# A change to a kernel

A Trainium2 kernel in raw Bass. Each change is traced through the code before it is run; then its result is given, and at the end why.

## The inputs

From the reference program:

~~~python
kernel_name = 'mk_gps_d1_gnn_r16_641b1f'
~~~

The reference program's inputs, by name, type and shape:

~~~text
x: float32 [3125, 256]
src: int32 [50000]
dst: int32 [50000]
L0_gnn_w1: float32 [256, 256]
L0_gnn_b1: float32 [256]
L0_gnn_w2: float32 [256, 256]
L0_gnn_b2: float32 [256]
L0_mix_Wqkv: float32 [768, 256]
L0_mix_bqkv: float32 [768]
L0_mix_Wproj: float32 [256, 256]
L0_mix_bproj: float32 [256]
L0_mix_temperature: float32 [1, 8, 1, 1]
L0_ffn_gate_w: float32 [256, 16]
L0_ffn_gate_b: float32 [16]
L0_ffn_w1: float32 [16, 256, 512]
L0_ffn_b1: float32 [16, 512]
L0_ffn_w2: float32 [16, 512, 256]
L0_ffn_b2: float32 [16, 256]
L0_ffn_gamma: float32 [256]
L0_ffn_beta: float32 [256]
~~~

## The kernel

This version passes the check below. Parts that the changes do not touch are left out, as marked.

~~~python
import numpy as np
import concourse.bass as bass
from concourse import mybir
from contextlib import ExitStack
F32 = mybir.dt.float32
F16 = mybir.dt.float16
BF16 = mybir.dt.bfloat16
I32 = mybir.dt.int32
I16 = mybir.dt.int16
U32 = mybir.dt.uint32
ALU = mybir.AluOpType
ACT = mybir.ActivationFunctionType
AX = mybir.AxisListType
N, D, E = 3125, 256, 50000
P, T = 125, 25
G = 5
EC = E // P
SLOT = 128
EARLY = 160
# ... lines 20 to 26 left out
GB = 8
SETS = 3
NBATCH = NQ // GB
H, DH = 8, 32
CH = 2 * P
CHUNKS = T // 2 + 1
# ... lines 33 to 44 left out
        self.tensor, self.at, self.end = tensor, start, end
    def take(self, shape, dt=F32, parts=128):
        size = int(np.prod(shape))
        words = size if dt in (F32, I32, U32) else (size + 1) // 2
        view = self.tensor[0:parts, self.at:self.at + words]
        self.at += words
        assert self.end is None or self.at <= self.end, (self.at, self.end)
        if dt is not F32:
            view = view.bitcast(dt)
        if len(shape) == 2:
            view = view.rearrange("p (a b) -> p a b", a=shape[0])
        if len(shape) == 3:
            view = view.rearrange("p (a b c) -> p a b c", a=shape[0], b=shape[1])
        return view
class Chain:
    def __init__(self, eng, sem):
        self.eng, self.sem, self.base, self.n = eng, sem, 0, 0
    def add(self, ins):
        ins.then_inc(self.sem, 1)
        self.n += 1
    def wait(self):
        self.eng.wait_ge(self.sem, self.base + self.n)
    def enter(self, i, first, per):
        self.start, self.per = self.base + self.n, per
        self.base, self.n = self.start + (i - first) * per, 0
# ... lines 70 to 72 left out
class Semaphores:
    def __init__(self, sem):
# ... lines 75 to 123 left out
        self.agg_add = sem("agg_add")
# ... lines 125 to 132 left out
        self.v_row_ok = sem("v_row_ok")
        self.diag_mm = sem("diag_mm")
        self.pairs_ok = sem("pairs_ok")
        self.head_mm = sem("head_mm")
        self.bias_ok = sem("bias_ok")
        self.kvT_ok = sem("kvT_ok")
# ... lines 139 to 150 stand in the diff
        self.den_terms_ok = sem("den_terms_ok")
        self.den_mm = sem("den_mm")
        self.den_rcp_ok = sem("den_rcp_ok")
        self.sel_mm = sem("sel_mm")
        self.q_pairs_ok = sem("q_pairs_ok")
        self.y_ld_mm = sem("y_ld_mm")
        self.y_mm = sem("y_mm")
        self.mix_ok = sem("mix_ok")
        self.proj_mm = sem("proj_mm")
        self.x_ok = sem("x_ok")
# ... lines 161 to 199 left out
def program(nc, x, src, dst, gnn_w1, gnn_b1, gnn_w2, gnn_b2, Wqkv, bqkv, Wproj, bproj, temperature,
            gate_w, gate_b, ffn_w1, ffn_b1, ffn_w2, ffn_b2, gamma, beta, out):
    ctx = ExitStack()
    with ctx:
        def sb(name, words):
            return ctx.enter_context(nc.sbuf_tensor(name, [128, words], F32))
        def sem(name):
            return ctx.enter_context(nc.semaphore(name))
# ... lines 208 to 214 left out
        ident = const.take([128])
        ident_h = const.take([128], BF16)
# ... lines 217 to 224 left out
        sel = const.take([4, 128], BF16)
# ... lines 226 to 263 left out
        c.at = max(c.at, edges_at + 4 * P)
# ... lines 265 to 273 left out
        wprojT = m.take([2, D])
# ... lines 275 to 278 left out
        sel_f = m.take([4, 128])
        selT = m.take([4, 128])
        a_neg = m.take([2, 128])
# ... lines 282 to 333 left out
        after = b.at
        b.at = sorting
# ... lines 336 to 343 left out
        b.at = sort_end = max(after, b.at)
        norm = b.take([T, 2 * H], parts=P)
# ... lines 346 to 356 left out
        msgs = [big[:, 3 * D * k + D:3 * D * k + 2 * D] for k in range(SETS * GB)]
        hot_src = big[:, 0:SETS * GB * 3 * D].rearrange("p (a k c) -> p a k c", a=SETS, k=GB)[:, :, :, 2 * D:2 * D + 128]
        kv = b.take([2, 4, 128])
        kv_lin = b.take([2, 128])
        kv_diag = b.take([2, 128])
        gram = b.take([2, 128])
        k_total = b.take([2])
        v_total = b.take([2])
        head_block = b.take([128])
        den_const = b.take([128], BF16, parts=1)
        den_ones = b.take([CH], BF16, parts=1)
        bucket_pack = b.take([NQ // 4], parts=1)
        bucket_words = b.take([NQ // 4], I32, parts=1)
        q_lin = b.take([2, CH])
        q_sq = b.take([2, CH])
        den_terms = b.take([2, CH])
        den_rcp = b.take([2, CH])
        assert b.at <= sort_end
        b = Region(big, features, NX * 2048)
        pairs = b.take([H, 512], parts=P)
        kd = b.take([2, H, 48], parts=P)
        k_v_rows = b.take([2, 2, 257], parts=P)
        k_sq = b.take([2, 128], parts=P)
# ... lines 380 to 391 stand in the diff
        diag_ps = [bank[2][:, 257:385], bank[3][:, 257:385]]
        sort_ps = bank[1][:, 0:NQ]
        ranks = bank[1][0:P, 0:EC]
        key_bank = [bank[0], bank[4]]
# ... lines 396 to 402 stand in the diff
        moe_rows = nc.dram_tensor("moe_rows", (2 * N + 2 * SLOT, D), F32).ap()
        tiled = lambda rows: rows.rearrange("(p t) c -> p t c", t=T)
        s = Semaphores(sem)
        m_out = [sem(f"m_out{j}") for j in range(G)]
        msgs_in = [sem(f"msgs_in{k}") for k in range(SETS * GB // 2)]
        tok_in = [sem(f"tok_in{k}") for k in range(4)]
# ... lines 409 to 411 left out
        block = ctx.enter_context(nc.Block())
# ... lines 413 to 424 left out
        def at(t, tiles):
            return isinstance(t, int) and t in tiles
        def batch_set(n, trips=None):
            if trips is None:
                return n, n % SETS, n // SETS + 1
            return n + trips * 12, n % SETS, n // SETS + 1 + trips * (12 // SETS)
        def chunks_by_three(eng, chunk):
            chunk(1, 1, None)
            with eng.Fori(0, (CHUNKS - 4) // 3) as i:
# ... lines 434 to 443 left out
        def _(sp):
            xt = tiled(x)
            def load_x(g):
                for lo, hi in ((0, 112), (112, P)):
                    sp.dma_start(x_sb[lo:hi, G * g:G * g + G, :], xt[lo:hi, G * g:G * g + G, :]).then_inc(s.x_in, 16)
            load_x(0)
            sp.dma_start(raw_w[:, 0:6, :], Wqkv.rearrange("(k p) c -> p k c", p=128)).then_inc(s.raw_in, 16)
            sp.wait_ge(s.bias_zero, 1)
            for view, dram in SMALL:
                sp.dma_start(view, dram).then_inc(s.bias_in, 16)
            sp.dma_start(w1_sb, gnn_w1.rearrange("(k p) f -> p k f", p=128)).then_inc(s.gnn_in, 16)
            sp.dma_start(raw_w[:, 6:8, :], Wproj.rearrange("(k p) c -> p k c", p=128)).then_inc(s.proj_in, 16)
            sp.dma_start(w2_sb, gnn_w2.rearrange("(k p) f -> p k f", p=128)).then_inc(s.gnn_in, 16)
            sp.dma_start(src_i, src.rearrange("(p e) -> p e", e=EC)).then_inc(s.edges_in, 16)
            sp.dma_start(dst_i, dst.rearrange("(p e) -> p e", e=EC)).then_inc(s.edges_in, 16)
            for g in range(1, T // G):
                sp.wait_ge(s.x_in, 32 * g)
                load_x(g)
            for view, dram in EXTRA:
                sp.dma_start(view, dram).then_inc(s.extra_in, 16)
            with sp.Fori(0, T // G) as g:
                for j in range(G):
                    sp.wait_ge(s.m_evac, g * G + j + 1)
                    sp.dma_start(tiled(msg_rows)[:, bass.ds(g * G + j, 1), :].rearrange("p a c -> p (a c)"),
                                 m_rows[:, j, :]).then_inc(m_out[j], 16)
            sp.dma_start(gate_w_sb, gate_w.rearrange("(k p) e -> p k e", p=128)).then_inc(s.gate_in, 16)
            sp.dma_start(gate_b_bc, gate_b.partition_broadcast(P)).then_inc(s.gate_in, 16)
            def load_expert(e):
                sp.dma_start(experts[:, e, 0:1024].rearrange("p (k f) -> p k f", k=2),
                             ffn_w1[e].rearrange("(k p) f -> p k f", p=128)).then_inc(s.w_in, 16)
                sp.dma_start(experts[:, e, 1024:2048].rearrange("p (c h) -> p c h", c=4),
# ... lines 475 to 481 stand in the diff
            sp.wait_ge(s.agg_add, NBATCH * GB)
            for i, e in enumerate([e for e in range(NX) if e not in early]):
                if i:
                    sp.wait_ge(s.x2_add, 3 * i // 2)
                load_expert(e)
            sp.wait_ge(s.route_mm, 3)
            sp.dma_start(b2_x, ffn_b2.partition_broadcast(128)).then_inc(s.late_in, 16)
            sp.dma_start(gamma_bc, gamma.partition_broadcast(P)).then_inc(s.late_in, 16)
            sp.dma_start(beta_bc, beta.partition_broadcast(P)).then_inc(s.late_in, 16)
            for k in range(2):
                sp.wait_ge(y_out[k], 16 * (NT // 2))
            for g in range(T // G):
                rows = slice(G * g, G * g + G)
                for view, dram in ((pick0, moe_rows[0:N]), (pick1, moe_rows[N:2 * N]), (own, xn2_rows)):
                    for lo, hi in ((0, 112), (112, P)):
                        sp.dma_start(view[lo:hi, rows, :], tiled(dram)[lo:hi, rows, :]).then_inc(fin_in[g], 16)
            for g in range(T // G):
                rows = slice(G * g, G * g + G)
                sp.wait_ge(s.fin_ok, (G - len(VECTOR_ADDS)) * (g + 1))
                sp.wait_ge(s.fin_ok_too, len(VECTOR_ADDS) * (g + 1))
                for lo, hi in ((0, 112), (112, P)):
                    sp.dma_start(tiled(out)[lo:hi, rows, :], pick0[lo:hi, rows, :]).then_inc(s.stored, 16)
            sp.wait_ge(s.stored, 32 * (T // G))
        @block.gpsimd
        def _(pool):
# ... lines 507 to 509 left out
            zero(ident)
# ... lines 511 to 515 left out
            chain.add(pool.memset(pair_w, 0.5 / N))
# ... lines 517 to 522 left out
            pool.affine_select(out=ident, in_=ident, compare_op=ALU.not_equal, fill=1.0, base=0,
# ... lines 524 to 534 left out
            alone(pool.memset(pair_w[96:128, 3:4], 0.25 / N))
            pool.tensor_copy(ident_h, ident).then_inc(s.consts, 1)
# ... lines 537 to 547 left out
            pool.tensor_copy(sel.rearrange("p a b -> p (a b)"), selw).then_inc(s.preps, 1)
# ... lines 549 to 578 left out
            pool.tensor_copy(sel_f, sel).then_inc(s.mix_const_ok, 1)
            def k_features(t, turn):
# ... lines 581 to 589 left out
                pool.tensor_tensor(k[:, :, DH:48], heads[:, :, 0:16], by.broadcast_to([P, H, 16]), ALU.mult).then_inc(s.kd_ok, 1)
                pool.wait_ge(s.kd_ok, t + 1)
                for h in range(5):
                    if h % 4 == 0 and not at(t, (0,)):
                        pool.wait_ge(s.head_mm, t * 2 + h // 4 - 1)
                    pool.tensor_tensor(pairs[:, h, :].rearrange("p (d i) -> p d i", i=DH),
                                       k[:, h, 0:DH].unsqueeze(1).broadcast_to([P, 16, DH]),
                                       windows(k[:, h, 1:DH + 1], 16, 1), ALU.mult).then_inc(s.pairs_ok, 1)
# ... lines 598 to 601 left out
            pool.tensor_copy(head_block.rearrange("p (h e) -> p h e", h=4),
                             head_mask.unsqueeze(2).broadcast_to([128, 4, DH])).then_inc(s.mix_const_ok, 1)
            for n in range(NQ):
                slot = n % (SETS * GB)
                if n >= SETS * GB:
                    pool.wait_ge(s.agg_mm, n - (SETS * GB - 1))
                pool.indirect_dma_start(msgs[slot], None, msg_rows,
                                        bass.IndirectOffsetOnAxis(edge_idx[:, n:n + 1], 0)).then_inc(msgs_in[slot // 2], 16)
            pool.wait_ge(s.agg_add, NBATCH * GB)
# ... lines 611 to 648 left out
        def _(act):
# ... lines 650 to 654 left out
            def evac_xnT(g, j):
                t = g * G + j
                act.wait_ge(s.xnT_mm, t + 1)
                act.activation(xnT[:, j, :, :], bview(0, 2, P), ACT.Copy).then_inc(s.xnT_ready, 1)
            def squares(t):
# ... lines 660 to 663 left out
                act.activation(sq, qkv[:, bass.ds(t, 1), 0:2 * D].rearrange("p a c -> p (a c)"), ACT.Square).then_inc(s.sq_ok, 1)
            def norm_roots(lo, hi):
                act.wait_ge(s.norm_part, hi)
                act.activation(norm[:, lo:hi, 0:H], norm[:, lo:hi, 0:H], ACT.Sqrt, scale=SCALE2)
                act.activation(norm[:, lo:hi, H:2 * H], norm[:, lo:hi, H:2 * H], ACT.Sqrt).then_inc(s.norm_root, 1)
# ... lines 669 to 685 left out
            def early(t, *picks):
                first = T - EARLY // 16
# ... lines 688 to 695 left out
            def front(g, rows_follow):
                for j in range(G):
# ... lines 698 to 713 left out
                    for half in range(2):
                        last = act.activation(qkv[:, bass.ds(t, 1), 384 * half:384 * half + 384].rearrange("p a c -> p (a c)"),
                                              bank[5 + half][0:P, 0:384], ACT.Copy)
# ... lines 717 to 721 left out
                    act.activation(m_rows[:, j, :], bank[4][0:P, 0:D], ACT.Copy).then_inc(s.m_evac, 1)
# ... lines 723 to 732 left out
            for k in range(4):
                act.wait_ge(s.wT_mm, k + 1)
                got = bview(4 + k, 4, 128)
                if k < 3:
                    for i in range(2):
                        last = act.activation(wqkvT[:, :, (2 * k + i) * 128:(2 * k + i + 1) * 128],
                                              got[:, 2 * i:2 * i + 2, :], ACT.Copy)
                else:
                    for i in range(2):
                        last = act.activation(wprojT[:, :, i * 128:(i + 1) * 128], got[:, 2 * i:2 * i + 2, :], ACT.Copy)
# ... lines 743 to 752 left out
            def k_rows(t, turn):
# ... lines 754 to 756 left out
                act.activation(kd_ps[turn], kd[:, turn, 5:8, :], ACT.Copy).then_inc(s.kd_ps_ok, 1)
                if not at(t, (0, 1)):
                    act.wait_ge(s.diag_mm, t - 1)
                act.activation(k_v_rows[:, turn, :, 0:128].rearrange("p g (h d) -> p g h d", h=4),
                               kd[:, turn, :, 0:DH].rearrange("p (g h) d -> p g h d", g=2), ACT.Copy).then_inc(s.k_row_ok, 1)
                if not at(t, (0, 1)):
                    act.wait_ge(s.head_mm, t * 2 - 2)
                act.activation(k_v_rows[:, turn, :, 128:256],
                               qkv[:, bass.ds(t, 1), 2 * D:3 * D].rearrange("p a (g c) -> p (a g) c", g=2),
                               ACT.Copy).then_inc(s.v_row_ok, 1)
            def k_squares(t, turn):
# ... lines 768 to 770 left out
                act.activation(k_sq, k_v_rows[:, turn, :, 0:128], ACT.Square).then_inc(s.k_sq_ok, 1)
# ... lines 772 to 779 left out
                k_squares(t, turn)
                if not at(t, (T - 1,)):
                    value_columns(t)
            act.wait_ge(s.sort_key_ok, 1)
            act.wait_ge(s.sort_rows_ok, 4)
# ... lines 785 to 851 stand in the diff
                q_chunk(u, 2, 2)
            q_chunk(CHUNKS - 2, 2, 1)
            q_chunk(CHUNKS - 1, 1, 0)
            def xn2T_of(g, turn, j):
                t = g * G + j
# ... lines 857 to 859 left out
                act.activation(xn2T[:, (turn + j) % 2, :, :], bview(3 + (turn + j) % 2, 2, P), ACT.Copy).then_inc(s.xn2T_ok, 1)
            def node_columns(t):
# ... lines 862 to 864 left out
                act.activation(nodeT[:, t % 2, :, :], bview(7, 2, P), ACT.Copy).then_inc(s.nodeT_ok, 1)
            def second_pass(g, turn):
                for j in range(G):
# ... lines 868 to 874 left out
                    for k in range(2):
                        last = act.activation(hT2[:, slot, k, :], bview(slot, 2, P)[:, k, :], ACT.Relu, bias=gnn_b1T[:, k:k + 1])
# ... lines 877 to 887 left out
            act.activation(b1T, bank[7][:, 0:NX * 4], ACT.Copy).then_inc(s.act_route_ok, 1)
# ... lines 889 to 894 left out
            def relu_tile(i, j, expert):
# ... lines 896 to 900 left out
                for c in range(4):
                    last = act.activation(hidT[:, j % 2, c, :], bview(2 + j % 2, 4, 128)[:, c, :], ACT.Relu,
# ... lines 903 to 921 left out
        def _(dve):
# ... lines 923 to 938 left out
            def normalise(lo, hi):
                for t in range(lo, hi):
                    dve.tensor_scalar(node[:, t, :], x_sb[:, t, :], mv[:, t, 0:1], rstd[:, t:t + 1],
                                      ALU.subtract, ALU.mult).then_inc(s.xn_ready, 1)
            def split_bias():
                dve.wait_ge(s.bias_in, 16 * len(SMALL))
                rows = bias_bc[0:96, :]
# ... lines 946 to 950 left out
                dve.tensor_copy(bias_parts[64:96, :], rows[64:96, :]).then_inc(s.bias_split, 1)
# ... lines 952 to 991 left out
            half = (SLOT - 1) / 2.0
# ... lines 993 to 999 left out
            dve.tensor_scalar(n_col, n_col, MAGIC, None, ALU.subtract).then_inc(s.sort_rows_ok, 1)
# ... lines 1001 to 1016 left out
            def columns(first, place, count, per, on_act):
                for c in range(count):
                    hot_q, hot_d = col_hot[(place + c) % RING]
                    col = lambda a: a[:, bass.ds(first + c, 1)]
                    if not (isinstance(first, int) and first + c < RING):
                        dve.wait_ge(s.col_mm, first + c - (RING - 1))
# ... lines 1023 to 1026 left out
            def norms(lo, hi, n):
# ... lines 1028 to 1032 left out
                dve.tensor_scalar(part[:, :, H:2 * H], part[:, :, H:2 * H], SCALE2 ** 0.5, None, ALU.mult).then_inc(s.norm_ok, 1)
# ... lines 1034 to 1043 left out
            def pair_product(t, turn, j):
# ... lines 1045 to 1047 left out
                dve.tensor_tensor(pairs[:, 5 + j, :].rearrange("p (d i) -> p d i", i=DH),
                                  kd[:, turn, 5 + j, 0:DH].unsqueeze(1).broadcast_to([P, 16, DH]),
                                  windows(kd_ps[turn][:, j, 1:DH + 1], 16, 1), ALU.mult).then_inc(s.pairs_too_ok, 1)
# ... lines 1051 to 1069 left out
            def hot_batch(first, trips=None):
                n, turn, _ = batch_set(first, trips)
                dve.tensor_tensor(hot_src[:, turn, :, :], iota_r.unsqueeze(1).broadcast_to([128, GB, 128]),
                                  edge_loc[:, bass.ds(n * GB, GB)].unsqueeze(2).broadcast_to([128, GB, 128]),
# ... lines 1074 to 1080 left out
            def add_pair(m, half, bucket):
                dve.wait_ge(s.agg_mm, m + 2)
                for j in range(2):
                    if not at(m + j, (0,)):
                        dve.wait_ge(s.agg_add, m + j)
                    rows = node[:, bass.ds(bucket[j], 1), :].rearrange("p a c -> p (a c)")
                    dve.tensor_tensor(rows, rows, agg_ps[2 * half + j][0:P, :], ALU.add).then_inc(s.agg_add, 1)
# ... lines 1088 to 1097 left out
            mask = head_mask.unsqueeze(2).broadcast_to([128, 4, DH])
            by_head = lambda v: v.rearrange("p (h e) -> p h e", h=4)
            for g in range(2):
                dve.scalar_tensor_tensor(by_head(a_neg[:, g, :]), by_head(diag_ps[g]), -1.0, mask, ALU.mult, ALU.mult)
# ... lines 1102 to 1104 left out
            for g in range(2):
                dve.scalar_tensor_tensor(by_head(gram[:, g, :]), by_head(lin_ps[g][:, 0:128]), 0.5 / N, mask, ALU.mult, ALU.mult)
                dve.scalar_tensor_tensor(by_head(kv_lin[:, g, :]), by_head(lin_ps[g][:, 128:256]), SCALE2 / N, mask, ALU.mult, ALU.mult)
                dve.tensor_scalar(k_total[:, g:g + 1], lin_ps[g][:, 256:257], SCALE2 / N, None, ALU.mult)
            for g in range(2):
                dve.tensor_scalar(v_total[:, g:g + 1], v_sum_ps[g], SCALE2 ** 2 / N, None, ALU.mult)
            for g in range(2):
                dve.wait_ge(s.kvT_mm, g + 1)
                dve.scalar_tensor_tensor(kv[:, g, :, :], bview(4 * g, 4, 128), 1.0, pair_w.unsqueeze(2).broadcast_to([128, 4, 128]),
                                         ALU.mult, ALU.mult).then_inc(s.kv_ok, 1)
            def q_rows(u, j):
                if not at(u, (0,)):
                    dve.wait_ge(s.qnT_mm, u * 2)
                dve.tensor_tensor(
                    q_row[:, j, :].rearrange("p (h d) -> p h d", h=H),
# ... lines 1120 to 1153 stand in the diff
            def add_bias(u, tiles):
                rows = x_sb[:, bass.ds(u * 2, tiles), :]
                dve.tensor_tensor(rows, rows, bsum_bc.unsqueeze(1).broadcast_to([P, tiles, D]), ALU.add).then_inc(s.bias_ok, 1)
            def add_mix(u, tiles):
# ... lines 1158 to 1164 stand in the diff
                ntiles = tiles if g == 0 else ahead
                adds = not (at(u, (CHUNKS - 1,)) and g == 1)
                m = half * 2 * GB + 2 * GB
                bucket = buckets(half * 4 + 4) if adds else None
                def adding(k):
                    if adds:
                        add_pair(m + 2 * k, k % 2, bucket[2 * k:2 * k + 2])
# ... lines 1172 to 1187 stand in the diff
                if g == 0 and ahead:
                    q_rows(u + 1, 0)
                adding(3)
                if adds and not (at(u, (CHUNKS - 1,)) and g == 0):
                    hot_batch(first * 4 + g * 2 + 4, trips)
                if ntiles:
                    den_terms_of(nu, ng, ntiles)
                adding(4)
# ... lines 1196 to 1207 stand in the diff
            def q_chunk(u, tiles, ahead, first, trips=None):
                for g in range(2):
                    q_half(u, g, tiles, ahead, first, trips)
            for j in range(2):
                q_rows(0, j)
            kv_diagonals()
            chain.wait()
# ... lines 1215 to 1227 stand in the diff
            add_pair(12, 0, bucket[12:14])
            add_pair(14, 1, bucket[14:16])
            hot_batch(3)
            den_rcp_of(0, 0, 2)
            q_chunk(0, 2, 2, 0)
# ... lines 1233 to 1239 stand in the diff
                dve.tensor_tensor(logits, bview(5, G, NX, P), gate_b_bc.unsqueeze(1).broadcast_to([P, G, NX]),
                                  ALU.add).then_inc(s.gate_ok, 1)
                dve.wait_ge(s.gate_ok, g + 1)
                apart(dve)
                for j in range(G):
                    last = dve.max(top_val[:, j, :], logits[:, j, :])
# ... lines 1246 to 1255 left out
            def second_pass(g, turn):
                for j in range(G + 1):
                    t = g * G + j
                    if j < G:
                        dve.wait_ge(s.f2_mm, t + 1)
                        rows = x_sb[:, bass.ds(t, 1), :].rearrange("p a c -> p (a c)")
                        dve.tensor_tensor(rows, rows, bank[2 + 4 * ((turn + j) % 2)][0:P, 0:D], ALU.add).then_inc(s.x2_add, 1)
                    if j:
                        dve.wait_ge(s.x2_add, t)
                        apart(dve)
                        rows = x_sb[:, bass.ds(t - 1, 1), :].rearrange("p a c -> p (a c)")
                        last = dve.bn_stats(stats[:, j - 1, :], rows)
# ... lines 1268 to 1276 left out
                chain.add(dve.reciprocal(rstd[:, 0:G], rstd[:, 0:G]))
# ... lines 1278 to 1281 left out
                for j in range(G):
                    t = g * G + j
                    rows = x_sb[:, bass.ds(t, 1), :].rearrange("p a c -> p (a c)")
                    dve.tensor_scalar(xn2[:, turn, j, :], rows, mv[:, j, 0:1], rstd[:, j:j + 1], ALU.subtract,
# ... lines 1286 to 1299 left out
            dve.tensor_tensor(weight[:, :, 0:1], score[:, :, 1:2], score[:, :, 0:1], ALU.subtract).then_inc(s.route_rows_ok, 1)
# ... lines 1301 to 1309 left out
            dve.tensor_tensor(count_x[:, 1:NX], last_slot[:, 1:NX], last_slot[:, 0:NX - 1], ALU.subtract).then_inc(s.route_rows_ok, 1)
# ... lines 1311 to 1320 left out
            dve.tensor_scalar(col_x, col_x, MAGIC, None, ALU.subtract).then_inc(s.route_rows_ok, 1)
# ... lines 1322 to 1357 left out
            dve.scalar_tensor_tensor(tok_scatter, ids, float(MID - N), out_row, ALU.add, ALU.add).then_inc(s.tok_ok, 1)
            def take_in(i, j, expert):
# ... lines 1360 to 1364 left out
                dve.tensor_copy(tokT[:, j % 2, :, :], bview(j % 2, 2, 128)).then_inc(s.tokT_ok, 1)
# ... lines 1366 to 1430 left out
        def _(pe):
            mm = pe.matmul
            pe.wait_ge(s.consts, 1)
            def transpose_rows(g, j):
# ... lines 1435 to 1441 left out
                rows = node[:, bass.ds(t, 1), :].rearrange("p a c -> p (a c)")
# ... lines 1443 to 1445 left out
            def columns(first, place, count, values):
                for c in range(count):
                    hot_q, hot_d = col_hot[(place + c) % RING]
                    pe.wait_ge(s.col_hot_ok, first + c + 1)
# ... lines 1450 to 1452 left out
                    mm(sort_ps, hot_d, hot_q, skip_group_check=True, **group).then_inc(s.col_mm, 1)
            def early(t, step):
                if t >= T - EARLY // 16:
                    first = (t - T) * 16 + EARLY + 4 * step
                    columns(first, first, 4, {c - 4 * step: first // 16 * 5 + n + 1 for n, c in enumerate(FRONT_ACT)})
            def front(g):
                for j in range(G):
# ... lines 1460 to 1490 left out
                    for k in range(2):
                        mm(bank[4][0:P, 0:D], hT[:, k, :], w2_sb[:, k, :], start=k == 0, stop=False)
                    mm(bank[4][0:P, 0:D], one_rows[:, 0:P], bias_parts[:, 3 * D:4 * D], start=False, stop=True).then_inc(s.m_mm, 1)
# ... lines 1494 to 1497 left out
            for k in range(4):
                for i in range(2):
                    for c in range(2):
                        last = pe.transpose(bview(4 + k, 4, 128)[:, 2 * i + c, :], raw_w[:, 2 * k + i, 128 * c:128 * c + 128], ident)
# ... lines 1502 to 1506 left out
            mm(bank[7][0:P, 0:NB], tri, cnt, start=True, stop=True)
            mm(bank[7][0:P, 64:64 + NB], ones[0:P, :], cnt, start=True, stop=True)
            mm(bank[7][0:NB, 128:129], cnt, ones[0:P, 0:1], start=True, stop=True).then_inc(s.sort_mm, 1)
# ... lines 1510 to 1515 left out
            mm(bank[5][0:NB, 0:1], tri_in, n_col, start=True, stop=True).then_inc(s.sort_mm, 1)
            def heads(t, turn, g):
# ... lines 1518 to 1520 left out
                for h in range(4):
                    last = mm(key_bank[g][32 * h:32 * h + 32, :], k_v_rows[:, turn, g, 128 + 32 * h:160 + 32 * h], pairs[:, 4 * g + h, :],
                              start=at(t, (0,)), stop=at(t, (T - 1,)), skip_group_check=True)
                last.then_inc(s.head_mm, 1)
            def k_tile(t, turn):
                last_one = at(t, (T - 1,))
                group = dict(stop=last_one, skip_group_check=True)
                rows = k_v_rows[:, turn, :, :]
# ... lines 1529 to 1534 left out
                for i in range(2):
                    last = mm(lin_ps[i], rows[:, i, 0:128], rows[:, i, :], start=at(t, (0,)), **group)
                for i in range(2):
                    mm(v_sum_ps[i], rows[:, i, 128:256], rows[:, i, 256:257], start=False, **group)
                pe.wait_ge(s.k_sq_ok, t + 1)
                for i in range(2):
                    last = mm(diag_ps[i], k_sq[:, i, :], rows[:, i, 128:256], start=False, **group)
# ... lines 1542 to 1549 left out
            mm(bank[5][0:1, 0:NQ], ones[0:NB, 0:1], past_end, start=True, stop=True).then_inc(s.sort_mm, 1)
# ... lines 1551 to 1553 left out
            for c in range(4):
                last = pe.transpose(bview(7, 4, 128)[:, c, :], sel_f[:, c, :], ident)
            last.then_inc(s.selT_mm, 1)
            for g in range(2):
                pe.wait_ge(s.kvT_ok, g + 1)
# ... lines 1559 to 1566 stand in the diff
                    pe.wait_ge(s.agg_add, n * GB + 2 * q - 2)
                pe.wait_ge(msgs_in[(turn * GB + 2 * q) // 2], rounds * 32)
                for k in (2 * q, 2 * q + 1):
                    slot = turn * GB + k
                    mm(agg_ps[k % 4], hot_src[:, turn, k, :], msgs[slot], start=True, stop=True,
                       skip_group_check=True).then_inc(s.agg_mm, 1)
            def q_rows_T(u, g, tiles):
# ... lines 1574 to 1608 stand in the diff
                n = u * 8 + g * 4 + c
# ... lines 1610 to 1638 stand in the diff
                nu, ng = (u, 1) if g == 0 else (u + 1, 0)
                ntiles = tiles if g == 0 else ahead
# ... lines 1641 to 1647 stand in the diff
                    elif ntiles:
                        sel_of(nu, ng, 0, ntiles)
                    edges(2 * c)
                    if c == 0:
                        y_terms(u, g, tiles)
                    y_pairs(u, g, c, tiles)
                    if c == 1 and ntiles:
                        gram_of(nu, ng, ntiles)
                    if c == 2 and ntiles:
                        den_of(nu, ng, ntiles)
# ... lines 1658 to 1667 stand in the diff
            pe.wait_ge(s.kv_ok, 2)
# ... lines 1669 to 1682 stand in the diff
            agg_pair(1, 2)
            den_of(0, 0, 2)
            agg_pair(1, 3)
            sel_of(0, 0, 0, 2)
            q_chunk(0, 2, 2, 0)
# ... lines 1688 to 1694 stand in the diff
                if t:
                    pe.wait_ge(s.nodeT_ok, t)
                for k in range(2):
                    last = pe.transpose(bview(7, 2, P)[:, k, :], node[:, t, 128 * k:128 * k + 128], ident[0:P, 0:P])
                last.then_inc(s.nodeT_mm, 1)
            def up(g, turn, j):
# ... lines 1701 to 1704 left out
                for f in range(2):
                    for k in range(2):
                        last = mm(bview((turn + j) % 2, 2, P)[:, f, :], w1_sb[:, k, 128 * f:128 * f + 128],
                                  nodeT[:, t % 2, k, :], start=k == 0, stop=k == 1)
                last.then_inc(s.f1_mm, 1)
            def down(g, turn, j):
# ... lines 1711 to 1715 left out
                for k in range(2):
                    last = mm(bank[2 + 4 * slot][0:P, 0:D], hT2[:, slot, k, :], w2_sb[:, k, :], start=k == 0, stop=k == 1)
                last.then_inc(s.f2_mm, 1)
            def rows_of(g, turn, j):
# ... lines 1720 to 1723 left out
                for k in range(2):
                    last = pe.transpose(bview(3 + (turn + j) % 2, 2, P)[:, k, :], xn2[:, turn, j, 128 * k:128 * k + 128],
                                        ident[0:P, 0:P])
                last.then_inc(s.xn2T_mm, 1)
            def gate(g, turn, j):
# ... lines 1729 to 1732 left out
                for k in range(2):
                    last = mm(bank[5][0:P, NX * j:NX * j + NX], xn2T[:, (turn + j) % 2, k, :], gate_w_sb[:, k, :],
# ... lines 1735 to 1755 left out
            pe.transpose(bank[7][:, 0:NX * 4], b1_rows, ident[0:NX * 4, 0:NX * 4]).then_inc(s.b1_mm, 1)
# ... lines 1757 to 1766 left out
            mm(bank[7][0:NX, 192:193], count_x, ones[0:P, 0:1], start=True, stop=True).then_inc(s.route_mm, 1)
            pe.wait_ge(s.route_rows_ok, 3)
            mm(bank[6][0:NX, 0:1], tri_in[0:NX, 0:NX], col_x, start=True, stop=True).then_inc(s.route_mm, 1)
# ... lines 1770 to 1777 left out
            mm(bank[6][0:1, 64:64 + NT], ones[0:NX, 0:1], past_x, start=True, stop=True).then_inc(s.route_mm, 1)
# ... lines 1779 to 1840 left out
~~~

## The check

Each version is built for the chip and then run in the instruction-level simulator with its race detector on. The run must end, and the outputs must be finite and agree with the reference within bounds. A version can fail by a data race, a semaphore race, a deadlock, NaN or inf, wrong values, a read of memory that it has not written, or a refusal by the build. The simulator fills memory that was never written with NaN and refuses most reads of bytes that still belong to an earlier tile.

## Change 1, to the kernel above

~~~diff
--- before.py
+++ after.py
@@ -139,12 +139,6 @@
         self.kvT_mm = sem("kvT_mm")
         self.kv_ok = sem("kv_ok")
         self.q_row_ok = sem("q_row_ok")
-        self.q_high_ok = sem("q_high_ok")
-        self.q_rest_ok = sem("q_rest_ok")
-        self.q_mid_ok = sem("q_mid_ok")
-        self.split_ok = sem("split_ok")
-        self.q_partsT_mm = sem("q_partsT_mm")
-        self.qT_ok = sem("qT_ok")
         self.qnT_mm = sem("qnT_mm")
         self.q_ld_ok = sem("q_ld_ok")
         self.gram_mm = sem("gram_mm")
@@ -380,12 +374,10 @@
         b.at = features
         q_pairs = b.take([2, 4, CH])
         q_row = b.take([2, D], parts=P)
-        q_rest = b.take([2, D], parts=P)
-        q_parts = b.take([2, H, 3 * DH], BF16, parts=P)
-        qT = b.take([2, 4 * CH], BF16, parts=96)
-        mixT = b.take([2, CH])
+        mixT = b.take([3, 2, CH])
         kvT = big[:, features:features + 1024].rearrange("p (a n) -> p a n", a=2)
-        bank = [ctx.enter_context(nc.psum_tensor(f"bank{i}", [128, 512], F32)) for i in range(8)]
+        two_banks = [ctx.enter_context(nc.psum_tensor(f"banks{i}", [128, 1024], F32)) for i in range(4)]
+        bank = [two_banks[i // 2][:, 512 * (i % 2):512 * (i % 2) + 512] for i in range(8)]
         def bview(i, a, c, parts=128, at=0):
             return bank[i][0:parts, at:at + a * c].rearrange("p (a c) -> p a c", a=a)
         lin_ps = [bank[2][:, 0:257], bank[3][:, 0:257]]
@@ -396,7 +388,11 @@
         kd_ps = [bank[5 + i][0:P, 0:144].rearrange("p (h d) -> p h d", h=3) for i in range(2)]
         v_sum_ps = [bank[2][:, 385:386], bank[3][:, 385:386]]
         agg_ps = [bank[4 + k // 2][:, 256 * (k % 2):256 * (k % 2) + 256] for k in range(4)]
-        q_partsT_ps = bank[7][0:96, :].bitcast(BF16).rearrange("p (h j n) -> p h j n", h=4, j=2)
+        y_ps = bank[0]
+        q_rowsT_ps = gram_ps = den_ps = bank[1]
+        proj_ps = bview(4, 2, D, P)
+        sums_ps = [bank[2], bank[3], bank[6], bank[7]]
+        two_sums_ps = [two_banks[k][:, :].rearrange("p (h n) -> p h n", h=2) for k in (1, 3)]
         iota_ps = bank[7][:, 0:NQ // 2].bitcast(F16)
         msg_rows = nc.dram_tensor("msg_rows", (N, D), F32).ap()
         xn2_rows = nc.dram_tensor("xn2_rows", (N, D), F32).ap()
@@ -475,7 +471,7 @@
                              ffn_w2[e].rearrange("(c p) h -> p c h", p=128)).then_inc(s.w_in, 16)
             early = range(-(-SETS * GB * 3 * D // 2048), phase // 2048)
             for e in early:
-                sp.wait_ge(s.split_ok, (2048 * (e + 1) - 1) // (3 * D) + 1)
+                sp.wait_ge(s.q_row_ok, (2048 * (e + 1) - 1) // (3 * D) + 1)
                 load_expert(e)
             sp.wait_ge(s.x_ok, CHUNKS)
             sp.dma_start(b1_rows, ffn_b1.rearrange("e (c p) -> (e c) p", p=128)).then_inc(s.b1_in, 16)
@@ -785,67 +781,37 @@
             key_tiles(act, k_tile)
             act.wait_ge(s.selT_mm, 1)
             act.activation(selT, bview(7, 4, 128), ACT.Copy).then_inc(s.selT_ok, 1)
-            def q_high(u, j):
-                t = u * 2 + j
-                act.wait_ge(s.q_row_ok, t + 1)
-                if not at(u, (0,)):
-                    act.wait_ge(s.q_partsT_mm, u * 2)
-                act.activation(q_parts[:, j, :, 0:DH], q_row[:, j, :].rearrange("p (h d) -> p h d", h=H),
-                               ACT.Copy).then_inc(s.q_high_ok, 1)
-            def q_mid(u, j):
-                act.wait_ge(s.q_rest_ok, u * 2 + j + 1)
-                act.activation(q_parts[:, j, :, DH:2 * DH], q_rest[:, j, :].rearrange("p (h d) -> p h d", h=H),
-                               ACT.Copy).then_inc(s.q_mid_ok, 1)
-            def q_columns(u, g, tiles):
-                half = u * 2 + g
-                act.wait_ge(s.q_partsT_mm, half + 1)
-                if not at(u, (0,)):
-                    act.wait_ge(s.sel_mm, half * 8 - 8)
-                act.activation(qT[:, g, 0:4 * P * tiles].rearrange("p (h j n) -> p h j n", h=4, j=tiles),
-                               q_partsT_ps[:, :, 0:tiles, 0:P], ACT.Copy).then_inc(s.qT_ok, 1)
             def q_terms(u, g, tiles):
                 half = u * 2 + g
                 act.wait_ge(s.qnT_mm, half + 1)
                 if not at(u, (0,)):
                     act.wait_ge(s.y_ld_mm, half - 1)
                     act.wait_ge(s.den_terms_ok, half - 1)
-                act.activation(q_lin[:, g, 0:P * tiles], bank[6][:, 0:P * tiles], ACT.Copy)
-                act.activation(q_sq[:, g, 0:P * tiles], bank[6][:, 0:P * tiles], ACT.Square).then_inc(s.q_ld_ok, 1)
+                    act.wait_ge(s.sel_mm, half * 8 - 8)
+                act.activation(q_lin[:, g, 0:P * tiles], q_rowsT_ps[:, 0:P * tiles], ACT.Copy)
+                act.activation(q_sq[:, g, 0:P * tiles], q_rowsT_ps[:, 0:P * tiles], ACT.Square).then_inc(s.q_ld_ok, 1)
             def squares_of(u, g, c, tiles):
                 n = u * 8 + g * 4 + c
                 for b in range(2):
                     act.wait_ge(s.sel_mm, n * 2 + b + 1)
                     if not (at(u, (0,)) and g == 0 and c < 2):
                         act.wait_ge(s.y_mm, n - 1)
-                    act.activation(q_pairs[:, c % 2, 2 * b:2 * b + 2, 0:P * tiles], bview(2 + b, 2, P * tiles),
+                    act.activation(q_pairs[:, c % 2, 2 * b:2 * b + 2, 0:P * tiles], two_sums_ps[b][:, :, 0:P * tiles],
                                    ACT.Square).then_inc(s.q_pairs_ok, 1)
             def q_half(u, g, tiles, ahead):
                 nu, ng = (u, 1) if g == 0 else (u + 1, 0)
                 ntiles = tiles if g == 0 else ahead
                 squares_of(u, g, 1, tiles)
-                if g and ahead == 2:
-                    q_mid(u + 1, 1)
                 if ntiles:
                     q_terms(nu, ng, ntiles)
                 squares_of(u, g, 2, tiles)
-                if ntiles:
-                    q_columns(nu, ng, ntiles)
                 squares_of(u, g, 3, tiles)
                 if ntiles:
                     squares_of(nu, ng, 0, ntiles)
-                if g == 0 and ahead:
-                    for j in range(ahead):
-                        q_high(u + 1, j)
-                    q_mid(u + 1, 0)
             def q_chunk(u, tiles, ahead):
                 for g in range(2):
                     q_half(u, g, tiles, ahead)
-            for j in range(2):
-                q_high(0, j)
-            for j in range(2):
-                q_mid(0, j)
             q_terms(0, 0, 2)
-            q_columns(0, 0, 2)
             squares_of(0, 0, 0, 2)
             q_chunk(0, 2, 2)
             with act.Fori(1, CHUNKS - 2) as u:
@@ -1120,34 +1086,24 @@
                     qkv[:, bass.ds(u * 2 + j, 1), 0:D].rearrange("p a (h d) -> p (a h) d", h=H),
                     norm[:, bass.ds(u * 2 + j, 1), 0:H].rearrange("p a h -> p (a h)").unsqueeze(2).broadcast_to([P, H, DH]),
                     ALU.mult).then_inc(s.q_row_ok, 1)
-            def q_rests(u, j):
-                dve.wait_ge(s.q_high_ok, u * 2 + j + 1)
-                dve.tensor_tensor(q_rest[:, j, :].rearrange("p (h d) -> p h d", h=H),
-                                  q_row[:, j, :].rearrange("p (h d) -> p h d", h=H), q_parts[:, j, :, 0:DH],
-                                  ALU.subtract).then_inc(s.q_rest_ok, 1)
-            def q_lows(u, j):
-                dve.wait_ge(s.q_mid_ok, u * 2 + j + 1)
-                dve.tensor_tensor(q_parts[:, j, :, 2 * DH:3 * DH], q_rest[:, j, :].rearrange("p (h d) -> p h d", h=H),
-                                  q_parts[:, j, :, DH:2 * DH], ALU.subtract).then_inc(s.split_ok, 1)
             def den_terms_of(u, g, tiles):
                 dve.wait_ge(s.gram_mm, u * 2 + g + 1)
-                dve.scalar_tensor_tensor(den_terms[:, g, 0:P * tiles], bank[g][:, CH:CH + P * tiles], k_total[:, g:g + 1],
+                dve.scalar_tensor_tensor(den_terms[:, g, 0:P * tiles], gram_ps[:, 0:P * tiles], k_total[:, g:g + 1],
                                          q_lin[:, g, 0:P * tiles], ALU.add, ALU.mult).then_inc(s.den_terms_ok, 1)
             def den_rcp_of(u, g, tiles):
                 dve.wait_ge(s.den_mm, u * 2 + g + 1)
-                dve.reciprocal(den_rcp[:, g, 0:P * tiles], bank[g][:, CH:CH + P * tiles]).then_inc(s.den_rcp_ok, 1)
-            def mix_of(u, g, tiles):
+                dve.reciprocal(den_rcp[:, g, 0:P * tiles], den_ps[:, 0:P * tiles]).then_inc(s.den_rcp_ok, 1)
+            def mix_of(u, g, tiles, first):
                 half = u * 2 + g
                 dve.wait_ge(s.y_mm, half * 4 + 4)
-                dve.wait_ge(s.den_rcp_ok, half + 1)
-                if not at(u, (0,)):
-                    dve.wait_ge(s.proj_mm, u)
-                dve.scalar_tensor_tensor(mixT[:, g, 0:P * tiles], bank[g][:, 0:P * tiles], v_total[:, g:g + 1],
+                if not at(u, (0, 1, 2)):
+                    dve.wait_ge(s.proj_mm, u - 2)
+                dve.scalar_tensor_tensor(mixT[:, first % 3, g, 0:P * tiles], y_ps[:, 0:P * tiles], v_total[:, g:g + 1],
                                          den_rcp[:, g, 0:P * tiles], ALU.add, ALU.mult).then_inc(s.mix_ok, 1)
             def kv_diagonals():
                 for g in range(2):
                     dve.wait_ge(s.kvT_mm, 4)
-                    chain.add(dve.scalar_tensor_tensor(a_neg[:, g, :], a_neg[:, g, :], -0.5 / N, bank[1][:, 128 * g:128 * g + 128],
+                    chain.add(dve.scalar_tensor_tensor(a_neg[:, g, :], a_neg[:, g, :], -0.5 / N, bank[0][:, 128 * g:128 * g + 128],
                                                        ALU.mult, ALU.subtract))
                     chain.wait()
                     dve.tensor_tensor(by_head(kv_diag[:, g, :]), by_head(a_neg[:, g, :]), mask, ALU.mult)
@@ -1158,7 +1114,7 @@
                 dve.wait_ge(s.proj_mm, u + 1)
                 rows = x_sb[:, bass.ds(u * 2, tiles), :]
                 dve.wait_ge(s.bias_ok, u + 1)
-                dve.tensor_tensor(rows, rows, bview(6, 2, D, P)[:, 0:tiles, :], ALU.add).then_inc(s.x_ok, 1)
+                dve.tensor_tensor(rows, rows, proj_ps[:, 0:tiles, :], ALU.add).then_inc(s.x_ok, 1)
             def q_half(u, g, tiles, ahead, first, trips):
                 half = u * 2 + g
                 nu, ng = (u, 1) if g == 0 else (u + 1, 0)
@@ -1172,16 +1128,7 @@
                 if g and not at(u, (0,)):
                     add_mix(u - 1, 2)
                 adding(0)
-                if g:
-                    mix_of(u, 0, tiles)
-                elif at(u, (CHUNKS - 1,)):
-                    mix_of(u - 1, 1, 2)
-                elif not at(u, (0,)):
-                    mix_of(u - 1, 1, 2)
                 adding(1)
-                if g:
-                    for j in range(ahead):
-                        q_lows(u + 1, j)
                 adding(2)
                 if g == 0:
                     add_bias(u, tiles)
@@ -1196,12 +1143,10 @@
                 if g == 0 and ahead == 2:
                     q_rows(u + 1, 1)
                 adding(5)
-                if g == 0 and ahead:
-                    for j in range(ahead):
-                        q_rests(u + 1, j)
                 adding(6)
                 if ntiles:
                     den_rcp_of(nu, ng, ntiles)
+                mix_of(u, g, tiles, first)
                 adding(7)
                 if adds and not (at(u, (CHUNKS - 1,)) and g == 0):
                     hot_batch(first * 4 + g * 2 + 5, trips)
@@ -1215,13 +1160,9 @@
             bucket = buckets(0)
             add_pair(0, 0, bucket[0:2])
             add_pair(2, 1, bucket[2:4])
-            for j in range(2):
-                q_rests(0, j)
             add_pair(4, 0, bucket[4:6])
             add_pair(6, 1, bucket[6:8])
             hot_batch(2)
-            for j in range(2):
-                q_lows(0, j)
             add_pair(8, 0, bucket[8:10])
             add_pair(10, 1, bucket[10:12])
             den_terms_of(0, 0, 2)
@@ -1233,7 +1174,6 @@
             chunks_by_three(dve, lambda u, first, trips: q_chunk(u, 2, 2, first, trips))
             q_chunk(CHUNKS - 2, 2, 1, CHUNKS - 2)
             q_chunk(CHUNKS - 1, 1, 0, CHUNKS - 1)
-            mix_of(CHUNKS - 1, 1, 1)
             add_mix(CHUNKS - 1, 1)
             def choose(g):
                 dve.wait_ge(s.gate_mm, g * G + G)
@@ -1559,8 +1499,10 @@
                 for c in range(4):
                     last = pe.transpose(bview(4 * g, 4, 128)[:, c, :], kvT[:, g, 128 * c:128 * c + 128], ident)
                 last.then_inc(s.kvT_mm, 1)
-            def agg_pair(first, q, trips=None):
+            def agg_pair(first, q, trips=None, mixed=None):
                 n, turn, rounds = batch_set(first, trips)
+                if mixed is not None:
+                    pe.wait_ge(s.x_ok, mixed)
                 if q == 0:
                     pe.wait_ge(s.hot_src_ok, n + 1)
                 if not (at(n, (0,)) and q < 2):
@@ -1574,35 +1516,24 @@
                 half = u * 2 + g
                 pe.wait_ge(s.q_row_ok, u * 2 + tiles)
                 if not (at(u, (0,)) and g == 0):
-                    pe.wait_ge(s.q_ld_ok, half)
-                if g == 0 and not at(u, (0, 1)):
-                    pe.wait_ge(s.x_ok, u - 1)
+                    pe.wait_ge(s.den_rcp_ok, half)
                 for j in range(tiles):
-                    last = pe.transpose(bank[6][:, P * j:P * j + P], q_row[:, j, 128 * g:128 * g + 128], ident[0:P, 0:P])
+                    last = pe.transpose(q_rowsT_ps[:, P * j:P * j + P], q_row[:, j, 128 * g:128 * g + 128], ident[0:P, 0:P])
                 last.then_inc(s.qnT_mm, 1)
-            def q_parts_T(u, g, tiles):
-                half = u * 2 + g
-                pe.wait_ge(s.split_ok, u * 2 + tiles)
-                if not (at(u, (0,)) and g == 0):
-                    pe.wait_ge(s.qT_ok, half)
-                for j in range(tiles):
-                    for h in range(4):
-                        last = pe.transpose(q_partsT_ps[:, h, j, 0:P], q_parts[:, j, 4 * g + h, :], ident_h[0:P, 0:P])
-                last.then_inc(s.q_partsT_mm, 1)
             def gram_of(u, g, tiles):
                 half = u * 2 + g
                 pe.wait_ge(s.q_ld_ok, half + 1)
-                if not at(u, (0,)):
-                    pe.wait_ge(s.mix_ok, half - 1)
-                mm(bank[g][:, CH:CH + P * tiles], gram[:, g, :], q_lin[:, g, 0:P * tiles], start=True, stop=True).then_inc(s.gram_mm, 1)
+                mm(gram_ps[:, 0:P * tiles], gram[:, g, :], q_lin[:, g, 0:P * tiles], start=True, stop=True).then_inc(s.gram_mm, 1)
             def den_of(u, g, tiles):
-                out_ = bank[g][:, CH:CH + P * tiles]
+                out_ = den_ps[:, 0:P * tiles]
                 pe.wait_ge(s.den_terms_ok, u * 2 + g + 1)
                 mm(out_, head_block, den_terms[:, g, 0:P * tiles], start=True, stop=False)
                 mm(out_, den_const, den_ones[:, 0:P * tiles], start=False, stop=True).then_inc(s.den_mm, 1)
             def y_terms(u, g, tiles):
-                y = bank[g][:, 0:P * tiles]
+                y = y_ps[:, 0:P * tiles]
                 pe.wait_ge(s.den_rcp_ok, u * 2 + g + 1)
+                if not (at(u, (0,)) and g == 0):
+                    pe.wait_ge(s.mix_ok, u * 2 + g)
                 mm(y, kv_lin[:, g, :], q_lin[:, g, 0:P * tiles], start=True, stop=False, skip_group_check=True)
                 mm(y, kv_diag[:, g, :], q_sq[:, g, 0:P * tiles], start=False, stop=False, skip_group_check=True).then_inc(s.y_ld_mm, 1)
             def sel_of(u, g, c, tiles):
@@ -1610,29 +1541,28 @@
                 if not (at(u, (0,)) and g == 0 and c == 0):
                     pe.wait_ge(s.q_pairs_ok, n * 2)
                 if c == 0:
-                    pe.wait_ge(s.qT_ok, u * 2 + g + 1)
-                w = P * tiles
-                for b in range(2):
-                    for h in (2 * b, 2 * b + 1):
-                        last = mm(bview(2 + b, 2, w)[:, h % 2, :], sel[0:96, c, :], qT[:, g, w * h:w * h + w], start=True, stop=True,
-                                  skip_group_check=True)
-                    last.then_inc(s.sel_mm, 1)
+                    pe.wait_ge(s.q_ld_ok, u * 2 + g + 1)
+                for h in range(4):
+                    last = mm(sums_ps[h][:, 0:P * tiles], sel_f[32 * h:32 * h + 32, c, :], q_lin[32 * h:32 * h + 32, g, 0:P * tiles],
+                              start=True, stop=True, skip_group_check=True)
+                    if h % 2:
+                        last.then_inc(s.sel_mm, 1)
             def y_pairs(u, g, c, tiles):
                 n = u * 8 + g * 4 + c
                 pe.wait_ge(s.q_pairs_ok, n * 2 + 2)
                 for h in range(4):
-                    last = mm(bank[g][32 * h:32 * h + 32, 0:P * tiles], kv[:, g, c, 32 * h:32 * h + 32], q_pairs[:, c % 2, h, 0:P * tiles],
+                    last = mm(y_ps[32 * h:32 * h + 32, 0:P * tiles], kv[:, g, c, 32 * h:32 * h + 32], q_pairs[:, c % 2, h, 0:P * tiles],
                               start=False, stop=c == 3, skip_group_check=True)
                 last.then_inc(s.y_mm, 1)
-            def project(u, tiles):
+            def project(u, first, tiles):
                 pe.wait_ge(s.mix_ok, u * 2 + 2)
                 if not at(u, (CHUNKS - 1,)):
-                    pe.wait_ge(s.q_ld_ok, u * 2 + 4)
+                    pe.wait_ge(s.agg_add, (u + 1) * 4 * GB + 2 * GB - 2)
                 else:
                     pe.wait_ge(s.x_ok, u)
                 for j in range(tiles):
                     for g in range(2):
-                        last = mm(bview(6, 2, D, P)[:, j, :], mixT[:, g, P * j:P * j + P], wprojT[:, g, :], start=g == 0, stop=g == 1)
+                        last = mm(proj_ps[:, j, :], mixT[:, first % 3, g, P * j:P * j + P], wprojT[:, g, :], start=g == 0, stop=g == 1)
                 last.then_inc(s.proj_mm, 1)
             def q_half(u, g, tiles, ahead, first, trips):
                 half = u * 2 + g
@@ -1641,7 +1571,7 @@
                 sums = not (at(u, (CHUNKS - 1,)) and g == 1)
                 def edges(k):
                     if sums:
-                        agg_pair(first * 4 + g * 2 + 2 + k // 4, k % 4, trips)
+                        agg_pair(first * 4 + g * 2 + 2 + k // 4, k % 4, trips, u if k == 0 and g and not at(u, (0,)) else None)
                 for c in range(4):
                     if c < 3:
                         sel_of(u, g, c + 1, tiles)
@@ -1658,10 +1588,8 @@
                     edges(2 * c + 1)
                     if c == 0 and ntiles:
                         q_rows_T(nu, ng, ntiles)
-                    if c == 1 and ntiles:
-                        q_parts_T(nu, ng, ntiles)
                     if c == 3 and g == 0 and not at(u, (0,)):
-                        project(u - 1, 2)
+                        project(u - 1, first - 1, 2)
             def q_chunk(u, tiles, ahead, first, trips=None):
                 for g in range(2):
                     q_half(u, g, tiles, ahead, first, trips)
@@ -1669,14 +1597,13 @@
             pe.wait_ge(s.selT_ok, 1)
             for g in range(2):
                 for c in range(4):
-                    last = mm(bank[1][:, 128 * g:128 * g + 128], selT[:, c, :], kv[:, g, c, :], start=c == 0, stop=c == 3,
+                    last = mm(bank[0][:, 128 * g:128 * g + 128], selT[:, c, :], kv[:, g, c, :], start=c == 0, stop=c == 3,
                               skip_group_check=True)
                 last.then_inc(s.kvT_mm, 1)
             pe.wait_ge(s.mix_const_ok, 5)
             q_rows_T(0, 0, 2)
             for q in range(4):
                 agg_pair(0, q)
-            q_parts_T(0, 0, 2)
             agg_pair(1, 0)
             agg_pair(1, 1)
             gram_of(0, 0, 2)
@@ -1688,7 +1615,7 @@
             chunks_by_three(pe, lambda u, first, trips: q_chunk(u, 2, 2, first, trips))
             q_chunk(CHUNKS - 2, 2, 1, CHUNKS - 2)
             q_chunk(CHUNKS - 1, 1, 0, CHUNKS - 1)
-            project(CHUNKS - 1, 1)
+            project(CHUNKS - 1, CHUNKS - 1, 1)
             pe.wait_ge(s.agg_add, NBATCH * GB)
             pe.wait_ge(s.x_ok, CHUNKS)
             def node_columns(t):
~~~

### Trace

1. Diff, hunk by hunk.
 - Six semaphores of the bf16 split go (`q_high_ok` to `qT_ok`).
 - `q_rest`, `q_parts`, `qT` go; `mixT` becomes `[3, 2, CH]`.
 - PSUM becomes four two-bank tensors, with `bank[i]` as views.
 - New names: `y_ps` is bank 0; `q_rowsT_ps`, `gram_ps`, `den_ps` are bank 1; `proj_ps` is bank 4; the sums are banks 2, 3, 6, 7.
 - SP: the loop over `early` waits on `q_row_ok` instead of `split_ok`.
 - ACT: the split steps and `q_columns` go; `q_terms` reads bank 1 and gains a `sel_mm` wait; squares read two banks at once.
 - DVE: rests and lows go; `mix_of` moves into the same half, after `adding(6)`; `kv_diagonals` reads bank 0.
 - PE: `agg_pair` gains an `x_ok` wait; `q_rows_T` waits on `den_rcp_ok`; `sel_of` multiplies fp32 `sel_f` by `q_lin` in 32-row tiles; `project` writes bank 4 and waits on `agg_add`.

2. Operands of the new `sel_of`. `sel_f[32 * h:32 * h + 32, c, :]` and `q_lin[32 * h:32 * h + 32, g, ...]` start at partitions 0, 32, 64, 96, the row tile starts the Trainium skill names. Both are fp32, M is 128, N is at most 250. Are rows 96 to 127 of `sel_f` filled? `pool.tensor_copy(sel_f, sel)` copies all 128 rows, and the `selT` product already needs the pattern for all four heads. The lines that build `selw` are left out. Four row tiles write four different banks, which keeps row tiles out of one bank.

3. Sums and squares. The increment falls on h = 1 and h = 3, so two per c. `squares_of` with b = 0 waits `n * 2 + 1` and reads `two_banks[1]` (banks 2, 3, heads 0 and 1). With b = 1 it waits `n * 2 + 2` and reads banks 6, 7 (heads 2, 3). Matmuls complete in program order, so h = 0 is covered by the count of h = 1. The next `sel_of` waits `q_pairs_ok` at `n * 2`, after all earlier squares.

4. Bank 1 over one half. The transposes write it, `q_terms` reads it and raises `q_ld_ok`, and `gram_of` waits `half + 1` of that. `den_terms_of` reads it, `den_of` waits `den_terms_ok`, `den_rcp_of` reads it, and the next `q_rows_T` waits `den_rcp_ok >= half`. For half 1 that is 1, supplied by the preamble's `den_rcp_of(0, 0, 2)`. The cycle is closed.

5. `q_lin` reuse. Its slot g is rewritten two halves later. `sel_mm >= half * 8 - 8` covers all eight increments of half - 2, `y_ld_mm >= half - 1` covers `y_terms`, and `den_terms_ok >= half - 1` covers the DVE read and the gram before it.

6. Bank 0. The diagonal products are written after `pe.wait_ge(s.kv_ok, 2)`, so the old kvT reads are done. DVE reads them in `chain.add` steps and later raises `den_rcp_ok`, which `y_terms(0, 0)` awaits. Later `y_terms` wait `mix_ok >= u * 2 + g`, so the single y bank is not overwritten before its mix.

7. Does `mix_of` in the same half deadlock? It waits `y_mm >= half * 4 + 4`. On PE, y_pairs c = 3 comes after `edges(6)`, which needs only the adds up to `adding(5)`. DVE has issued those before `mix_of`. `edges(7)` follows and needs no later add. No cycle. The dropped `den_rcp_ok` wait concerned a reciprocal made a half earlier on DVE itself; it stays ordered because on PE `y_terms` waits `den_rcp_ok >= u * 2 + g + 1` before the `y_pairs` whose `y_mm` count `mix_of` awaits.

8. `mixT` slots. `mix_of(u, g)` writes slot `first % 3` and waits `proj_mm >= u - 2`, meaning projects 0 to u - 3 are done, the last user of that slot. `project(u - 1, first - 1, 2)` reads the matching one.

9. Bank 4 now holds both `agg_ps[0]`, `agg_ps[1]` and `proj_ps` (`bview(4, 2, D, P)`, 512 words). Question: has DVE read the last messages in bank 4 when `project` writes? In `q_half(u, 0)` the edges use batches 4u+2 and 4u+3, messages 32u+16 to 32u+31. `k % 4` puts 32u+28 and 32u+29 in bank 4, issued by `edges(6)`; 32u+30 and 32u+31 go to bank 5 by `edges(7)`. `project(u - 1, ...)` follows `edges(7)`.

10. The wait there is `pe.wait_ge(s.agg_add, (u + 1) * 4 * GB + 2 * GB - 2)` with parameter u - 1, so 32u + 14. For u = 1 it is 46. Preamble adds are messages 0 to 15, and `q_half(u, 0)` starts at m = 32u + 16, which is 48 for u = 1. So 46 is met before this half's first add. Reading messages 60 and 61 out of bank 4 needs `agg_add >= 62`.

11. Does another wait on PE supply it? `edges(7)` has q = 3, n = 4u+3: `n * GB + 2 * q - 2` = 7 * 8 + 4 = 60, covering messages up to 59 only. `mix_ok >= 2` is the previous chunk's, raised after its `adding(6)`, whose messages are 44 and 45. `q_pairs_ok` and `q_ld_ok` come from ACT, whose own waits are on PE counts and on `den_terms_ok` of an older half. `den_terms_ok` for the next half, awaited in `den_of`, is raised just after `adding(3)`. `hot_src_ok` was awaited at `edges(4)`. `msgs_in` depends on `agg_mm`, a PE count. None implies that the adds of 60 and 61 have run.

12. DVE side: `adding(6)` is `add_pair(m + 12, ...)`, here m = 48, messages 60 and 61. It waits `agg_mm >= 62` and reads `agg_ps[0]` and `agg_ps[1]`. The `agg_mm` count it needs is raised by PE before `project`. The PE write of bank 4 and these DVE reads therefore have no order in either direction. They share bank and quadrants, which the Trainium skill describes as a collision needing a semaphore; if PE is first, the messages are also overwritten by projection sums.

13. The other direction is covered: `edges(0)` with g = 1 passes `mixed = u`, so PE waits `x_ok >= u`, after `add_mix(u - 1)` has read bank 4. That does not help the reads in step 12. The middle trip u = 6 gives wait 206 against a needed 222, and u = 12 gives 398 against 414. The final `project(12, 12, 1)` waits `x_ok >= 12`. On DVE its adds of messages 412 and 413 come before `mix_of(12, 0)`, whose `mix_ok` is covered by the count of 26, so that one is ordered.

14. Any SP early load would wait `q_row_ok`, raised when the q part of a qkv row has been read by `q_rows`, the producer at the front of the old chain. This would serve the q part of the row; the k and v parts were used before kv was formed.

15. Weighing. Bank 4 in `q_half(1, 0)` is unordered between PE's `project(0)` and DVE's read of messages 60 and 61, and the same holds on each later chunk. No printed wait closes it, and no earlier deadlock or refusal appears. The timing may let values survive, but an ordering check should report the conflict first. The forecast is a data race on PSUM bank 4.

Verdict before the run: it fails with a data race (chance of passing: 6 in 100).

### Result

The version failed with a data race.

~~~text
PsumBankConflict: PSUM bank conflict (core 0): DVE READ(banks2) and the earlier PE WRITE(banks2) both use PSUM bank 4, partitions 0-31, and nothing orders them: the earlier instruction is PE instruction #1360 and engine DVE is only synchronized with PE instructions through #1350.
Prior Instruction I-12258 :  PE Matmult out=[dt.float32@banks2_set+256:[[1024, 125], [1, 256]]] in=[dt.float32@mid_set+2816:[[4352, 128], [1, 256]], dt.float32@big_set+29278:[[32768, 128], [1, 125]]] start_tensor_calc=False stop_tensor_calc=True tile_size=(128, 128) tile_position=(0, 0)  update:S[proj_mm]++1
Current Instruction I-7117 : DVE TensorTensor out=[dt.float32@node_buf_set:R[DVE_tmp_7124][[6400, 125], [1, 256]]] in=[dt.float32@node_buf_set:R[DVE_tmp_7124][[6400, 125], [1, 256]], dt.float32@banks2_set:[[1024, 125], [1, 256]]] op=AluOpType.add  update:S[agg_add]++1
~~~

## Trying a fix

Steps 10 to 12 found this. PE #1360 updates `proj_mm`, the last `project` matmul on `banks2_set+256`, in bank 4; the DVE add updating `agg_add` reads `agg_ps[0]`, synchronized only through #1350. The `- 2` target is 16 short: message 61 needs 62, not 46.

~~~diff
--- before.py
+++ after.py
@@ -1558,5 +1558,5 @@
                 pe.wait_ge(s.mix_ok, u * 2 + 2)
                 if not at(u, (CHUNKS - 1,)):
-                    pe.wait_ge(s.agg_add, (u + 1) * 4 * GB + 2 * GB - 2)
+                    pe.wait_ge(s.agg_add, (u + 1) * 4 * GB + 4 * GB - 2)
                 else:
                     pe.wait_ge(s.x_ok, u)
~~~

The targets become 62, 222 and 414 for chunks 1, 6 and 12, so both reads of bank 4 by `adding(6)` precede the projection. Those adds need only `agg_mm` counts that `edges(6)` has raised, and they stand before `mix_of` on DVE, so no deadlock appears. Messages 62 and 63 use bank 5. The remaining risk is a fault in later chunks or left-out lines that this conflict hid; the printed waits for `mixT`, bank 0 and bank 1 appear sufficient. Chance of passing: 88 in 100.

The patched version passed the check.

The run confirms that 62, 222 and 414 suffice in the simulator; the patched version was not run on a chip. The patch cures the fault; it holds `project`, and what follows it on PE, until those two adds are done. In the forecast, "need only `agg_mm` counts" is false: `add_pair` also waits for `agg_add` at `m + j`, which earlier adds on DVE supply. The passing run shows no other fault.

## Why change 1 failed

By the Trainium skill's PSUM page, two engines on one bank and quadrant must be ordered. Before the change the projection went to bank 6, apart from `agg_ps`, so its writes never met these adds. On a chip (not run), overlap raises a collision error and corrupts the read, and a late read gets projection sums.

The trace in hindsight. The forecast was right, and by the right cause; steps 9 to 12 decided it. The passing run bears out the count that step 10 asked for. The counts for the middle and last trips recount correctly, though no run shows those trips separately.

Step 7 is false in "needs only the adds up to `adding(5)`": for n = 7, `edges(6)` waits 7·8 + 4 − 2 = 58, so `adding(4)` (messages 56 and 57) suffices. The no-deadlock conclusion stands.

Step 14 rested on left-out layout, and step 2 partly on the unseen `selw` lines; the patched version keeps both places and passes.

To carry over. When a PSUM result moves into a bank that another engine still uses, compute the count at which that engine's last access before the write is done, and compare it with the writer's wait and with every earlier wait on the writer's engine.
